# A change to a kernel

A Trainium2 kernel in raw Bass. Each change is traced through the code before it is run; then its result is given, and at the end why.

## The inputs

From the reference program:

~~~python
kernel_name = 'mk_gnn_resnorm_d4_gnn_r32_20a787'
~~~

The reference program's inputs, by name, type and shape:

~~~text
x: float32 [6250, 64]
src: int32 [100000]
dst: int32 [100000]
edge_attr_32: float32 [100000, 32]
edge_type_2: int32 [100000]
L0_gnn_relation_emb: float32 [2, 64]
L0_gnn_att_w: float32 [128, 1]
L0_gnn_att_b: float32 [1]
L0_gnn_W_w: float32 [64, 64]
L0_gnn_W_b: float32 [64]
L1_gnn_W_std: float32 [64, 64]
L1_gnn_a_src_std: float32 [64]
L1_gnn_a_dst_std: float32 [64]
L1_gnn_b_std: float32 [64]
L1_gnn_W_skip: float32 [128, 64]
L1_gnn_a_src_skip: float32 [64]
L1_gnn_a_dst_skip: float32 [64]
L1_gnn_b_skip: float32 [64]
L2_gnn_Wq: float32 [64, 64]
L2_gnn_bq: float32 [64]
L2_gnn_Wk: float32 [64, 64]
L2_gnn_bk: float32 [64]
L2_gnn_Wf: float32 [64, 64]
L2_gnn_bf: float32 [64]
L3_gnn_Wq: float32 [3, 64, 64]
L3_gnn_Wk: float32 [3, 64, 64]
L3_gnn_Wv: float32 [3, 64, 64]
L3_gnn_Wo: float32 [3, 64, 64]
L3_gnn_We: float32 [3, 32, 4]
L3_gnn_Wem: float32 [3, 160, 32]
L3_gnn_bem: float32 [3, 32]
L3_gnn_gn: float32 [3, 64]
L3_gnn_bn: float32 [3, 64]
L3_gnn_ge: float32 [3, 32]
L3_gnn_be: float32 [3, 32]
~~~

## The kernel

This version passes the check below. Parts that the changes do not touch are left out, as marked.

~~~python
from contextlib import ExitStack, contextmanager
import math
import numpy as np
import concourse.bass as bass
from concourse import mybir
F32 = mybir.dt.float32
I32 = mybir.dt.int32
BF16 = mybir.dt.bfloat16
F32R = mybir.dt.float32r
ALU = mybir.AluOpType
ACT = mybir.ActivationFunctionType
AX = mybir.AxisListType
# ... lines 13 to 16 left out
K = 28
CHUNKS = 28
KT = K * CHUNKS
EP = P * KT
LOOPS = CHUNKS // 2
BIG = 1.0e30
REP = 4
# ... lines 24 to 27 left out
class Link:
    def __init__(self, eng, sem, base=0):
        self.eng, self.sem, self.base, self.n = eng, sem, base, 0
    def __call__(self, ins):
        self.n += 1
        ins.then_inc(self.sem, 1)
        self.eng.wait_ge(self.sem, self.base + self.n)
# ... lines 35 to 47 left out
def views(piece, shapes):
    out, at = {}, 0
    for name, shape in shapes.items():
# ... lines 51 to 54 left out
        elif len(shape) == 4:
            ap = ap.rearrange("p (a b c) -> p a b c", b=shape[2], c=shape[3])
        elif len(shape) == 5:
# ... lines 58 to 102 left out
def edge_rows_after(dram, n):
    return dram[n:EP + n, :].rearrange("(p k) w -> p k w", p=P)
def offset(ap):
    return bass.IndirectOffsetOnAxis(ap=ap, axis=0)
# ... lines 107 to 121 left out
def start(nc, g, a):
    with phase(nc) as ph:
# ... lines 124 to 126 left out
        later.update(pairs)
        later["b_rows"] = ph.sbuf("b_rows", [P, 2, K, D])[:]
# ... lines 129 to 131 left out
        g.before, g.after = ph.sbuf("before", [P, P]), ph.sbuf("after", [P, P])
        ph.now = ph.block(drained=False)
        ready = prepare(nc, g, a, ph, banks, work, halves, later["b_rows"])
        layer0_edges(nc, g, a, ph, banks, later, ready)
def prepare(nc, g, a, ph, banks, tiles, halves, b_rows):
# ... lines 137 to 209 left out
    def _(gp):
# ... lines 211 to 216 left out
        for k in range(K):
            gp.indirect_dma_start(b_rows[:, 0, k, :], None, g.d_x[:, :],
# ... lines 219 to 221 left out
    def _(v):
# ... lines 223 to 238 left out
        with v.Fori(0, LOOPS) as t:
            for b in range(2):
                cols = bass.ds((2 * t + b) * K, K)
                v.wait_ge(s["onehot_used"][b], t + 1)
                nc.vector.tensor_tensor(lo_hot[:, b], iota_w[:], mid(lo_b[:, cols], P), ALU.is_equal)
                nc.vector.tensor_tensor(hi_hot[:, b], iota_w[:, 0:C, :], mid(hi_b[:, cols], C),
# ... lines 245 to 280 left out
        table_row(g.src[:, 0:KT], src_i[:], lo_i[:], lo_f[:], hi_f[:])
        link(nc.vector.memset(g.src[:, KT:], 0))
# ... lines 283 to 298 left out
        link(nc.vector.scalar_tensor_tensor(g.key[:], typ_i[:], float(NP), g.src[:, 0:KT], ALU.mult, ALU.add))
# ... lines 300 to 318 left out
    def _(pe):
# ... lines 320 to 323 left out
        with pe.Fori(0, LOOPS) as t:
# ... lines 325 to 347 left out
def layer0_edges(nc, g, a, ph, banks, tiles, ready):
# ... lines 349 to 353 left out
    s = ph.signals("pool_steps spread_link dve_link keys_f keys_turned pairs_ready  sums_copied "
                   "zeros_set b_turned x_spread seed_taken loaded shifted exp_done",
                   "b_loaded spread_done added0 added1 added2 added3 idx_ready pairs_used")
    b_rows, pairs, earlier, sums = (tiles[n] for n in "b_rows pairs earlier sums".split())
    b_f = ph.sbuf("b_f", [P, 2, D, K])
# ... lines 359 to 361 left out
    idx = ph.sbuf("idx", [P, 2, K], I32)
# ... lines 363 to 376 left out
    def _(sp):
# ... lines 378 to 380 left out
        with sp.Fori(0, LOOPS) as t:
            for b in range(2):
                cols = bass.ds((2 * t + b) * K, K)
                sp.wait_ge(s["b_turned"], 2 * t + b + 1)
                sp.dma_start(b_rows[:, 1 - b], edge_rows_after(g.d_b64, K)[:, cols, :]).then_inc(s["b_loaded"][1 - b], 16)
    @block.vector
    def _(v):
# ... lines 388 to 405 left out
        with v.Fori(0, LOOPS) as t:
            for b in range(2):
                chunk = 2 * t + b
                link = Link(v, s["dve_link"], chunk * LINKS)
                cols = bass.ds(chunk * K, K)
                v.wait_ge(s["pairs_used"][b], t + 1)
                nc.vector.tensor_copy(key_f[:, b], g.key[:, cols]).then_inc(s["keys_f"], 1)
# ... lines 413 to 419 left out
                v.wait_ge(s["b_turned"], chunk + 2)
                first = b_f[:, b, :, 0]
                link(nc.vector.scalar_tensor_tensor(first, g.seed[:, 0:D], g.same[:, bass.ds(chunk * K, 1)], first,
                                                    ALU.mult, ALU.add))
                for f0, f1 in SPREAD:
                    part = flat(b_f[:, b, f0:f1, :])
                    last = nc.vector.tensor_tensor_scan(part, ps_same[b][:, 0:MASK_ROWS * K], part, 0.0,
                                                        ALU.mult, ALU.add)
                last.then_inc(s["spread_done"][b], 1)
                v.wait_ge(s["spread_done"][b], t + 1)
                nc.vector.tensor_copy(g.seed[:, 0:D], b_f[:, b, :, K - 1]).then_inc(s["seed_taken"], 1)
# ... lines 431 to 442 left out
                nc.vector.tensor_copy(idx[:, b], idx_f[:]).then_inc(s["idx_ready"][b], 1)
                assert link.n == LINKS, link.n
    @block.tensor
    def _(pe):
        for b in range(2):
            pe.sem_inc(s["pairs_used"][b], 1)
        with pe.Fori(0, LOOPS) as t:
            for b in range(2):
# ... lines 451 to 461 left out
                pe.wait_ge(s["spread_done"][b], t + 1)
                pe.wait_ge(s["sums_copied"], chunk + 1)
                for i, (k0, k1) in enumerate(SG):
                    for k in range(k0, k1):
                        mm = nc.tensor.matmul(ps_sum[:, i, (k - k0) * D:(k - k0 + 1) * D],
                                              pairs[:, b, k, :], b_f[:, b, :, k], start=True, stop=True)
                mm.then_inc(s["pairs_used"][b], 1)
    @block.scalar
    def _(act):
        act.sem_inc(s["sums_copied"], 1)
        act.sem_inc(s["b_turned"], 1)
        def turn_b(chunk, b, loads):
            nc.scalar.copy(mask_rows(ps_same[b])[:, :, 1:], mid(g.same[:, bass.ds(chunk * K + 1, K - 1)], MASK_ROWS))
            act.wait_ge(s["b_loaded"][b], 16 * loads)
            nc.scalar.copy(b_f[:, b], b_rows[:, b].rearrange("p k f -> p f k")).then_inc(s["b_turned"], 1)
# ... lines 477 to 480 left out
        nc.scalar.copy(b_f[:, 0], b_rows[:, 0].rearrange("p k f -> p f k")).then_inc(s["b_turned"], 1)
        with act.Fori(0, LOOPS) as t:
            for b in range(2):
                act.wait_ge(s["pairs_used"][1 - b], t + b + 1)
                act.wait_ge(s["seed_taken"], 2 * t + b + 1)
                turn_b(2 * t + b + 1, 1 - b, t + 1)
# ... lines 487 to 493 left out
    def _(gp):
# ... lines 495 to 504 left out
        with gp.Fori(0, LOOPS) as t:
            for b in range(2):
                chunk = 2 * t + b
                gp.wait_ge(s["idx_ready"][b], t + 1)
                gp.wait_ge(s["sums_copied"], chunk + 2)
                for k in range(K):
# ... lines 511 to 516 left out
                    gp.indirect_dma_start(g.d_acc[r][:, :], offset(idx[:, b, k:k + 1]), sums[:, b, k, :], None,
                                          compute_op=ALU.add).then_inc(added[b][r], 16)
        for r in range(REP):
            for b in range(2):
                gp.wait_ge(added[b][r], 16 * (PER * LOOPS + 1))
# ... lines 522 to 525 left out
COLS = {"gat": 7}
PICKED = max(COLS.values())
AHEAD = 2
STEPS = AHEAD + CHUNKS
# ... lines 530 to 537 left out
def edge_tiles(kind, update=False, clear=None, **_):
    X = COLS.get(kind, 0)
    H = NH if kind == "multi" else 1
    R = D + 2 * H
    TW = {"gat": D + 2, "dot": 2 * D, "multi": 2 * D + DE if update else 2 * D}[kind]
    BW = {"gat": 1, "dot": D, "multi": D + DE if update else D}[kind]
    EW = DE if kind == "multi" else 1
    tiles = dict(b_rows=[P, K, BW], b_f=[P, 2, BW, K], values=[P, 2, R, K], state=[P, K, R],
                 prod=[P, K, D if kind != "gat" else 1], e_rows=[P, 2, K, EW],
                 e_T=[P, K // 4 if kind == "multi" else 1, P], sq=[P, K, EW],
                 zeros=[P, 96])
    tiles.update(mx=[D + H, P + 1], sm=[D + H, P + 1], fac=[D + H, 2, P])
    if kind == "multi":
        tiles.update(em_rows=[P, 1, K, EW], em_out=[P, K, EW])
    if X:
        tiles.update(found=[P, max(EARLY, X - EARLY), TW, SET])
    return dict(rows=[P, 2, K, TW]), tiles
class Picks:
    def __init__(self, nc, ph, kind, ahead):
        X = self.X = COLS[kind]
        self.ahead, self.first = ahead, AHEAD - ahead
        self.s = ph.signals("hot_link hot_made keys_loaded cols_done cols_taken pair_link pairs_made", prefix="pick_")
# ... lines 560 to 562 left out
def step_keys(g, X, step):
    return g.d_key[bass.ds((step - 1) * X * P, X * P)].partition_broadcast(P)
def load_first_keys(nc, g, sp, pk):
    sp.dma_start(pk.keys[:], step_keys(g, pk.X, pk.first + 1)).then_inc(pk.s["keys_loaded"], 16)
def one_hots(nc, g, act, pk, n, place, first=False):
    if not first:
        act.wait_ge(pk.s["cols_done"], pk.X * (n - 2))
    act.wait_ge(pk.s["keys_loaded"], 16 * n)
# ... lines 571 to 575 left out
    X = pk.X
# ... lines 577 to 592 left out
def edges(nc, g, ph, banks, rows, tiles, ready, kind, pk=None, a=None, update=False, clear=None, ahead=0):
# ... lines 594 to 596 left out
    table = {"gat": g.d_t66, "dot": g.d_t128, "multi": g.d_t160 if update else g.d_t128}[kind]
    TW = table.shape[1]
    v0 = TW - D if kind != "gat" else 0
    k0 = TW - 2 * D
    spread = {"gat": g.d_b1, "dot": g.d_b64, "multi": g.d_b96 if update else g.d_b64}[kind]
    BW = spread.shape[1]
    seed0 = D + 1 if kind == "gat" else 0
# ... lines 604 to 608 left out
    wide_rows = kind != "gat"
    MR = SPREAD_ROWS if wide_rows else 1
    PARTS = 1
# ... lines 612 to 620 left out
    X = COLS.get(kind, 0)
    KG = K - X
    s = ph.signals("pool_steps sp_steps we_read state_init dve_link logits_done exps_done loaded e_turned e_copied "
                   "we_product we_ready em_copied norm_filled pre_ready gelu_done centred squared var_ready rooted tail_saved "
                   "b_loaded b_turned spread_done mask_ready q_first q_done carried em_first em_spread factors_wide states_done states_turned zeros_set "
                   "states_half tails_wide tails_turned join_link tails_shifted tails_exp tails_joined tails_given stored "
                   "first_link",
                   "idx_ready e_loaded gathered rows_used e_ready e_stored em_loaded em_stored", "edge_")
    rows = rows["rows"]
    b_rows, b_f, values, state, prod, e_rows, e_T, sq, zeros = (
        tiles[n] for n in "b_rows b_f values state prod e_rows e_T sq zeros".split())
    idx = ph.sbuf("idx", [P, 2, K], I32)
    given = ph.sbuf("given", [P, FZ])
    carry = ph.sbuf("carry", [P, D]) if kind != "gat" else None
    maxima = ph.sbuf("maxima", [P, H, K + 1])
    logits = ph.sbuf("logits", [P, H, K])
    factors = ph.sbuf("factors", [P, 2, H, K])
    first_f = ph.sbuf("first_f", [P, H])
    stat = ph.sbuf("stat", [P, 2, K])
    if multi:
        w_cat = ph.sbuf("w_cat", [P, 16 + P])
        we_rows = ph.sbuf("we_rows", [P, K, NH])
        gs = ph.sbuf("gs", [P, 2, DE])
    prime = ph.sbuf("prime", [1, 5])
    wide = ph.sbuf("tail_maxima", [P, FZ])
    mx, sm, fac = (tiles[n] for n in "mx sm fac".split())
    if X:
        picks, keys, hot, member, found = pk.s, pk.keys[:], pk.hot, pk.member, tiles["found"]
        AH, AT = pk.ahead, pk.first
        ps_cols = [banks[:, i % RING, 0:SET * TW] for i in range(X)]
    ps_eT, ps_em, ps_both, ps_same, ps_w, ps_keep = (
        banks[:, 0], banks[:, 1:3], banks[:, 1:4], banks[:, 5, 256:], banks[:, 5], banks[:, 6:8])
    ps_q = banks[:, 4, 0:HEAD_ROWS * K]
    q_rows = ps_q.rearrange("p (f k) -> p f k", k=K)
    same_w = ps_same[:, 0:MR * K].rearrange("p (f k) -> p f k", k=K)
    weights = ps_w[:, 0:H * K].rearrange("p (h k) -> p h k", k=K)
    keep_z = ps_w[:, H * K:2 * H * K].rearrange("p (h k) -> p h k", k=K)
    keep = flat(ps_keep)[:, 0:(H * FR if multi else FR) * K].rearrange("p (f k) -> p f k", k=K)
    ps_t, ps_b = banks[:, 3, 0:2 * P], banks[:, 3, 2 * P:2 * P + 2 * FZ]
    THIRDS = [(i, q, min(q + 3, G4)) for i, q in enumerate(range(0, G4, 3))]
    def product(i, q0, q1):
        return ps_both[:, i, 0:(q1 - q0) * (16 + P)].rearrange("p (q x) -> p q x", x=16 + P)
    em_rows, em_out = (tiles[n] for n in ("em_rows", "em_out")) if multi else (None, None)
    norm = ps_em.rearrange("p a x -> p (a x)")[:, 0:K * DE].rearrange("p (k f) -> p k f", f=DE)
    def e_columns(b, q):
# ... lines 666 to 677 stand in the diff
            sp.dma_start(w_cat[:], a["w_cat"]).then_inc(s["loaded"], 16)
            if not update:
                sp.dma_start(g.d_em[EP:EP + K, :], g.d_edge[0:K, :]).then_inc(s["em_stored"][1], 16)
            if update:
                sp.dma_start(gs[:], a["e_norm"].partition_broadcast(P)).then_inc(s["loaded"], 16)
        for n in range(2, AH + 4 if X else 2):
            sp.wait_ge(picks["hot_made"], n - 1)
            sp.dma_start(keys, step_keys(g, X, n + AT)).then_inc(picks["keys_loaded"], 16)
        if clear is not None:
            sp.wait_ge(s["zeros_set"], 1)
        sp.wait_ge(ready["spread_done"], 16 * C)
        if update:
            sp.dma_start(em_rows[:, 0], edge_rows(g.d_em)[:, 0:K, :]).then_inc(s["em_loaded"][0], 16)
        for c in range(2):
            if c:
                sp.wait_ge(s["b_turned"], c)
            sp.dma_start(b_rows[:], edge_rows(spread)[:, c * K:c * K + K, :]).then_inc(s["b_loaded"], 16)
        def one(t, b, more):
            chunk = 2 * t + b
            cols = bass.ds(chunk * K, K)
            if multi:
                if update:
# ... lines 700 to 708 stand in the diff
            if X and more:
                sp.sem_inc(s["sp_steps"], 1)
                sp.wait_ge(picks["hot_made"], chunk + AH + 3)
                sp.dma_start(keys, step_keys(g, X, chunk + AH + 4 + AT)).then_inc(picks["keys_loaded"], 16)
            if clear is not None:
                sp.dma_start(edge_rows(clear)[:, cols, :], mid(zeros[:], K)).then_inc(s["e_stored"][b], 16)
            if kind == "dot":
                sp.dma_start(edge_rows(g.d_edge)[:, cols, :],
                             edge_rows(a["edge_pad"])[:, cols, :]).then_inc(s["e_stored"][b], 16)
        pairs(sp, one)
# ... lines 719 to 725 stand in the diff
    @block.gpsimd
    def _(gp):
        def gather(t, b, columns):
            gp.wait_ge(s["rows_used"][b], t + 1)
            gp.wait_ge(s["idx_ready"][b], t + 1)
            gp.sem_inc(s["pool_steps"], 1)
            for k in range(columns):
                gp.indirect_dma_start(rows[:, b, k, :], None, table[:, :],
                                      offset(idx[:, b, k:k + 1])).then_inc(s["gathered"][b], 16)
        if X:
            gather(0, 0, KG - X * AH)
            gather(0, 1, KG)
        with gp.Fori(1 if X else 0, LOOPS) as t:
            for b in range(2):
                gather(t, b, KG)
        gp.wait_ge(ready["spread_done"], 16 * C)
        gp.wait_ge(ready["seeded"], 16)
        gp.wait_ge(s["gathered"][0], 16 * (KG * LOOPS - (X * AH if X else 0)))
        gp.wait_ge(s["gathered"][1], 16 * KG * LOOPS)
    @block.scalar
    def _(act):
        def turn_e(n):
            for half, (q0, q1) in enumerate(HALVES):
                act.wait_ge(s["e_turned"], 2 * n + half + 1)
                nc.scalar.copy(flat(e_T[:, q0:q1, :]), ps_eT[:, 0:(q1 - q0) * P]).then_inc(s["e_copied"], 1)
        def widen_mask(start):
            nc.scalar.copy(same_w[:, :, 1:], mid(g.same[:, bass.ds(start + 1, K - 1)], MR)).then_inc(s["mask_ready"], 1)
        def copy_logits(chunk):
            act.wait_ge(s["we_product"], chunk + 1)
            for i, q0, q1 in THIRDS:
                cp = nc.scalar.copy(we_rows[:, 4 * q0:4 * q1, :].rearrange("p (q k) h -> p q (k h)", k=4),
                                    product(i, q0, q1)[:, :, 0:16])
            cp.then_inc(s["we_ready"], 1)
        def save_product(chunk, cols):
            act.wait_ge(s["em_stored"][0], 16 * (chunk + 1))
            for i, q0, q1 in THIRDS:
                cp = nc.scalar.copy(em_out[:, 4 * q0:4 * q1, :].rearrange("p (q k) f -> p q k f", k=4),
                                    product(i, q0, q1)[:, :, 16:].rearrange("p q (k f) -> p q k f", k=4))
            cp.then_inc(s["em_copied"], 1)
            act.wait_ge(s["em_copied"], chunk + 2)
            act.dma_start(edge_rows(g.d_em)[:, cols, :], em_out[:]).then_inc(s["em_stored"][0], 16)
        def turn_b(chunk, b):
            act.wait_ge(s["b_loaded"], 16 * (chunk + 1))
            nc.scalar.copy(b_f[:, b], b_rows[:].rearrange("p k f -> p f k")).then_inc(s["b_turned"], 1)
        act.dma_start(prime[0:1, 0:1], g.d_x[0:1, 0:1]).then_inc(s["stored"], 16)
        for n in range(2, AH + 3 if X else 2):
            one_hots(nc, g, act, pk, n, n % 2, n == 2)
            one_hots_end(nc, act, pk, n, n % 2)
        for b in range(2):
            if update:
                act.dma_start(prime[0:1, 2 + b:3 + b], g.d_x[0:1, 0:1]).then_inc(s["e_stored"][b], 16)
        if multi:
            act.dma_start(prime[0:1, 4:5], g.d_x[0:1, 0:1]).then_inc(s["em_stored"][0], 16)
        act.wait_ge(s["state_init"], 1)
        widen_mask(0)
        for b in range(2):
            turn_b(b, b)
# ... lines 783 to 789 stand in the diff
                turn_e(chunk)
            if update:
                act.wait_ge(s["pre_ready"], chunk + 1)
                nc.scalar.activation(norm, norm, ACT.Gelu_apprx_tanh).then_inc(s["gelu_done"], 1)
                act.wait_ge(s["centred"], chunk + 1)
                nc.scalar.activation(sq[:], norm, ACT.Square).then_inc(s["squared"], 1)
                act.wait_ge(s["var_ready"], chunk + 1)
                nc.scalar.activation(stat[:, 1], stat[:, 1], ACT.Sqrt).then_inc(s["rooted"], 1)
# ... lines 798 to 804 stand in the diff
                copy_logits(chunk)
            if X and more:
                one_hots(nc, g, act, pk, chunk + AH + 3, (b + AH + 1) % 2)
            act.wait_ge(s["logits_done"], chunk + 1)
            nc.scalar.activation(weights, factors[:, 1], ACT.Exp)
            if multi:
                nc.scalar.activation(keep_z[:, :, 1:], factors[:, 0, :, 1:], ACT.Exp)
            nc.scalar.activation(first_f[:], factors[:, 0, :, 0], ACT.Exp).then_inc(s["exps_done"], 1)
            for h in range(H):
                wide = nc.scalar.activation(keep[:, h * FR:(h + 1) * FR, 1:], mid(factors[:, 0, h, 1:], FR), ACT.Exp)
            wide.then_inc(s["factors_wide"], 1)
            if multi:
# ... lines 817 to 829 stand in the diff
            act.wait_ge(s["states_done"], chunk + 1)
            nc.scalar.copy(state[:, :, FA:], values[:, b, FA:, :].rearrange("p f k -> p k f")).then_inc(s["states_turned"], 1)
            act.wait_ge(s["states_turned"], chunk + 3)
            act.dma_start(edge_rows(states)[:, cols, :], state[:]).then_inc(s["stored"], 16)
        pairs(act, one)
        act.wait_ge(s["tails_shifted"], 1)
        nc.scalar.activation(flat(fac[:]), flat(fac[:]), ACT.Exp).then_inc(s["tails_exp"], 1)
        act.wait_ge(s["stored"], 16 * (CHUNKS + 1))
        for b in range(2):
            if update:
                act.wait_ge(s["e_stored"][b], 16 * (LOOPS + 1))
        if multi:
            act.wait_ge(s["em_stored"][0], 16 * (CHUNKS + 1))
    @block.tensor
    def _(pe):
        def columns(n, place, first=False):
            pe.wait_ge(picks["hot_made"], n)
            for i in range(X):
                if i >= RING:
                    pe.wait_ge(picks["cols_taken"], X * (n - 1) + i - RING + 1)
                elif not first:
                    last_user = max(x for x in range(X) if x % RING == i)
                    pe.wait_ge(picks["cols_taken"], X * (n - 2) + last_user + 1)
                for j in range(SETS):
                    for part in range(2):
                        mm = nc.tensor.matmul(ps_cols[i], hot[:, place, i, j, :], flat(g.pair[:, part, j]),
                                              start=(j, part) == (0, 0), stop=(j, part) == (SETS - 1, 1))
                mm.then_inc(picks["cols_done"], 1)
        if X:
            pe.wait_ge(picks["pairs_made"], SETS)
            columns(1, 1, True)
            for n in range(2, AH + 3):
                columns(n, n % 2)
            with pe.Fori(0, LOOPS - 1) as t:
                for b in range(2):
                    columns(2 * t + b + AH + 3, (b + AH + 1) % 2)
        def join_tails():
            pe.wait_ge(s["tails_wide"], 1)
            if multi:
                pe.wait_ge(s["em_copied"], CHUNKS + 1)
            nc.tensor.transpose(ps_t[0:FZ, 0:P], g.tail[:, 0:FZ], g.ident[:])
            nc.tensor.transpose(ps_t[0:FZ, P:2 * P], wide[:], g.ident[:]).then_inc(s["tails_turned"], 1)
            pe.wait_ge(s["tails_joined"], 1)
            nc.tensor.transpose(ps_b[:, 0:FZ], sm[:, 0:P], g.ident[0:FZ, 0:FZ])
# ... lines 874 to 877 left out
        pe.wait_ge(s["loaded"], 16 * (2 if update else 1))
        def turn(n, b):
            for half, (q0, q1) in enumerate(HALVES):
# ... lines 881 to 885 left out
                mm.then_inc(s["e_turned"], 1)
        def sums(chunk, b, round_):
            pe.wait_ge(s["em_copied"], chunk + 1)
            pe.wait_ge(s["em_spread"], chunk + 1)
            for i, (q0, q1) in enumerate(HALVES):
                nc.tensor.matmul(ps_em[:, i, 0:(q1 - q0) * P], g.ident[:],
                                 b_f[:, b, D:D + DE, 4 * q0:4 * q1].rearrange("p f k -> p k f"), start=True, stop=False)
            pe.wait_ge(s["em_loaded"][0], 16 * (chunk + 1))
# ... lines 894 to 902 left out
        with pe.Fori(0, LOOPS) as t:
            for b in range(2):
                chunk = 2 * t + b
                if update:
# ... lines 907 to 920 left out
    LINKS = {"gat": 6, "dot": 12, "multi": 17 if update else 11}[kind] + (3 if X else 0)
    @block.vector
    def _(v):
        def take(n, buf, at, i0, i1, link):
# ... lines 925 to 927 left out
            for i in range(i0, i1):
                v.wait_ge(picks["cols_done"], X * (n - 1) + i + 1)
                nc.vector.tensor_tensor(found[:, i - i0], ps_cols[i].rearrange("p (w c) -> p w c", c=SET),
                                        mid(member[:, i], TW), ALU.mult).then_inc(picks["cols_taken"], 1)
            v.wait_ge(picks["cols_taken"], X * (n - 1) + i1)
            link(nc.vector.tensor_reduce(rows[:, buf, at + i0:at + i1, :], found[:, 0:i1 - i0], AX.X, ALU.add))
        for b in range(2):
            nc.vector.tensor_copy(idx[:, b], g.src[:, b * K:b * K + K]).then_inc(s["idx_ready"][b], 1)
        for b in range(2):
            v.sem_inc(s["rows_used"][b], 1)
        if not X:
            v.wait_ge(ready["spread_done"], 16 * C)
# ... lines 940 to 953 left out
        if update:
            v.wait_ge(s["loaded"], 32)
        def spread_value(chunk, b, start, before):
            v.wait_ge(s["b_turned"], chunk + 1)
            first = b_f[:, b, :, 0]
            nc.vector.scalar_tensor_tensor(first, before, g.same[:, bass.ds(start, 1)], first,
                                           ALU.mult, ALU.add).then_inc(s["spread_done"], 1)
            v.wait_ge(s["spread_done"], 2 * chunk + 1)
            v.wait_ge(s["mask_ready"], chunk + 1)
            part = flat(b_f[:, b])
            nc.vector.tensor_tensor_scan(part, ps_same[:, 0:K], part, 0.0, ALU.mult, ALU.add).then_inc(s["spread_done"], 1)
        def first_q(chunk, b):
            v.wait_ge(s["b_turned"], chunk + 1)
            v.wait_ge(s["carried"], chunk + 1)
            first = b_f[:, b, 0:D, 0]
            nc.vector.scalar_tensor_tensor(first, carry[:], g.same[:, bass.ds(chunk * K, 1)], first,
# ... lines 970 to 972 left out
        def spread_q(b, i):
            for f0 in range(0, HEAD_ROWS, MR):
                last = nc.vector.tensor_tensor_scan(ps_q[:, f0 * K:(f0 + MR) * K], ps_same[:, 0:MR * K],
                                                    flat(b_f[:, b, i * HEAD_ROWS + f0:i * HEAD_ROWS + f0 + MR, :]),
                                                    0.0, ALU.mult, ALU.add)
            return last
        def product_q(G, i):
            f0, f1 = i * HEAD_ROWS, (i + 1) * HEAD_ROWS
            nc.vector.tensor_tensor(prod[:, :, f0:f1], G[:, :, k0 + f0:k0 + f1],
                                    q_rows.rearrange("p f k -> p k f"), ALU.mult)
            return nc.vector.tensor_copy(carry[:, f0:f1], q_rows[:, :, K - 1])
        def first_em(chunk, b, before):
            v.wait_ge(s["b_turned"], chunk + 1)
            first = b_f[:, b, D:, 0]
            nc.vector.scalar_tensor_tensor(first, before, g.same[:, bass.ds(chunk * K, 1)], first,
                                           ALU.mult, ALU.add).then_inc(s["em_first"], 1)
        def spread_em(chunk, b):
            v.wait_ge(s["em_first"], chunk + 1)
            v.wait_ge(s["mask_ready"], chunk + 1)
            for f0 in range(D, BW, MR):
                part = flat(b_f[:, b, f0:f0 + MR, :])
                last = nc.vector.tensor_tensor_scan(part, ps_same[:, 0:MR * K], part, 0.0, ALU.mult, ALU.add)
            last.then_inc(s["em_spread"], 1)
        if X:
            link = Link(v, s["first_link"])
            for n in range(1, AH + 1):
                at = KG - X * (AH + 1 - n)
                take(n, 0, at, 0, EARLY, link)
                take(n, 0, at, EARLY, X, link)
            take(AH + 1, 0, KG, 0, EARLY, link)
            v.wait_ge(ready["spread_done"], 16 * C)
            v.wait_ge(ready["seeded"], 16)
        if wide_rows:
            nc.vector.tensor_copy(carry[:], g.seed[:, 0:D]).then_inc(s["carried"], 1)
        else:
            spread_value(0, 0, 0, g.seed[:, seed0:seed0 + BW])
        if update:
            first_em(0, 0, g.seed[:, D:BW])
            spread_em(0, 0)
        if X:
            take(AH + 1, 0, KG, EARLY, X, link)
        def one(t, b, more):
            chunk = 2 * t + b
            link = Link(v, s["dve_link"], chunk * LINKS)
            G, B, V = rows[:, b], b_f[:, b].rearrange("p f k -> p k f"), values[:, b]
            cut_c = g.cut[:, bass.ds(chunk * K, K)]
# ... lines 1019 to 1031 stand in the diff
                link(spread_q(b, 1))
                v.wait_ge(s["gelu_done"], chunk + 1)
                v.wait_ge(s["e_loaded"][b], 16 * (t + 1))
                link(nc.vector.tensor_tensor(norm, norm, e, ALU.add))
                link(nc.vector.tensor_reduce(stat[:, 0], norm, AX.X, ALU.add))
                nc.vector.scalar_tensor_tensor(norm, bc(stat[:, 0], DE), -1.0 / DE, norm,
                                               ALU.mult, ALU.add).then_inc(s["centred"], 1)
                link(product_q(G, 1))
                v.wait_ge(s["squared"], chunk + 1)
                link(nc.vector.tensor_reduce(stat[:, 1], sq[:], AX.X, ALU.add))
                nc.vector.tensor_scalar(stat[:, 1], stat[:, 1], 1.0 / DE, 1e-5, ALU.mult, ALU.add).then_inc(s["var_ready"], 1)
                v.wait_ge(s["centred"], chunk + 1)
                link(nc.vector.tensor_tensor(norm, norm, mid(gs[:, 0], K), ALU.mult))
                v.wait_ge(s["rooted"], chunk + 1)
                link(nc.vector.reciprocal(stat[:, 1], stat[:, 1]))
                link(nc.vector.tensor_tensor(norm, norm, bc(stat[:, 1], DE), ALU.mult))
# ... lines 1048 to 1054 stand in the diff
                    if i:
                        spread = spread_q(b, i)
                        if i == NH - 1:
                            spread.then_inc(s["q_done"], 1)
                            v.wait_ge(s["q_done"], chunk + 1)
                        else:
                            link(spread)
                    copied = product_q(G, i)
                    if i < NH - 1:
                        link(copied)
                copied.then_inc(s["carried"], 1)
                v.wait_ge(s["carried"], chunk + 2)
                link(nc.vector.tensor_reduce(logits[:].rearrange("p h k -> p k h"),
                                             prod[:].rearrange("p k (h d) -> p k h d", h=H), AX.X, ALU.add))
                if kind == "dot":
                    link(nc.vector.scalar_tensor_tensor(logits[:, 0], logits[:, 0], 0.2, logits[:, 0],
                                                        ALU.mult, ALU.max))
            if multi:
                v.wait_ge(s["we_ready"], chunk + 1)
                nc.vector.scalar_tensor_tensor(logits[:], logits[:], 0.25, we_rows[:].rearrange("p k h -> p h k"),
                                               ALU.mult, ALU.add).then_inc(s["we_read"], 1)
                v.wait_ge(s["we_read"], chunk + 2)
            for h in range(H):
                last = nc.vector.tensor_tensor_scan(maxima[:, h, 1:], cut_c, logits[:, h], maxima[:, h, 0:1],
                                                    ALU.add, ALU.max)
            link(last)
            nc.vector.tensor_tensor(factors[:, 1], logits[:], maxima[:, :, 1:], ALU.subtract)
            link(nc.vector.tensor_tensor(factors[:, 0], maxima[:, :, 0:K], mid(cut_c, H), ALU.add))
            nc.vector.tensor_tensor(factors[:, 0], factors[:, 0], maxima[:, :, 1:], ALU.subtract).then_inc(s["logits_done"], 1)
            v.wait_ge(s["logits_done"], chunk + 1)
            v.wait_ge(s["states_turned"], chunk + 1)
            nc.vector.tensor_copy(V[:, FZ:R, :], maxima[:, :, 1:])
            nc.vector.tensor_copy(maxima[:, :, 0:1], maxima[:, :, K:K + 1])
            v.wait_ge(s["exps_done"], chunk + 1)
            nc.vector.tensor_copy(V[:, D:FZ, :], weights)
            nc.vector.tensor_tensor(V[:, 0:D, :].rearrange("p (h d) k -> p h d k", h=H),
                                    G[:, :, v0:v0 + D].rearrange("p k (h d) -> p h d k", h=H),
                                    weights.unsqueeze(2).to_broadcast([P, H, HF, K]),
# ... lines 1093 to 1099 stand in the diff
                                    before[:, 0:D].rearrange("p (h d) -> p h d", h=H),
                                    bc(first_f[:], HF), ALU.mult)
            link(nc.vector.tensor_tensor(given[:, D:FZ], before[:, D:FZ], first_f[:], ALU.mult))
            v.wait_ge(s["rows_used"][b], t + 2)
            link(nc.vector.tensor_tensor(V[:, 0:FZ, 0], V[:, 0:FZ, 0], given[:], ALU.add))
            v.wait_ge(s["factors_wide"], chunk + 1)
            if multi:
                nc.vector.tensor_tensor_scan(flat(V[:, D:FZ, :]), flat(keep_z), flat(V[:, D:FZ, :]), 0.0,
                                             ALU.mult, ALU.add)
            for f0, f1, m in SCANS:
                last = nc.vector.tensor_tensor_scan(flat(V[:, f0:f1, :]), flat(keep[:, m:m + f1 - f0, :]),
                                                    flat(V[:, f0:f1, :]), 0.0, ALU.mult, ALU.add)
                if f1 == FA:
                    last.then_inc(s["states_half"], 1)
            last.then_inc(s["states_done"], 1)
            v.wait_ge(s["states_done"], chunk + 1)
            if X and (more or b == 0):
                take(chunk + AH + 2, 1 - b, KG, EARLY, X, link)
            assert link.n == LINKS or not more, (kind, update, link.n)
        pairs(v, one)
        nc.vector.memset(mx[:, 0:1], -BIG)
        nc.vector.memset(sm[:, 0:1], 0.0)
        nc.vector.tensor_copy(g.tail[:, 0:R], values[:, 1, :, K - 1])
        widen_maxima(nc, wide, values[:, 1, FZ:R, K - 1], D, H).then_inc(s["tails_wide"], 1)
        link = Link(v, s["join_link"])
        v.wait_ge(s["tails_wide"], 1)
        v.wait_ge(s["tails_turned"], 1)
        link(nc.vector.tensor_tensor_scan(mx[:, 1:], g.pass_cut[0:FZ, :], ps_t[0:FZ, P:2 * P], mx[:, 0:1],
                                          ALU.add, ALU.max))
        nc.vector.tensor_tensor(fac[:, 1], ps_t[0:FZ, P:2 * P], mx[:, 1:], ALU.subtract)
        link(nc.vector.tensor_tensor(fac[:, 0], mx[:, 0:P], g.pass_cut[0:FZ, :], ALU.add))
        nc.vector.tensor_tensor(fac[:, 0], fac[:, 0], mx[:, 1:], ALU.subtract).then_inc(s["tails_shifted"], 1)
        v.wait_ge(s["tails_exp"], 1)
        link(nc.vector.tensor_tensor(fac[:, 1], fac[:, 1], ps_t[0:FZ, 0:P], ALU.mult))
        nc.vector.tensor_tensor_scan(sm[:, 1:], fac[:, 0], fac[:, 1], sm[:, 0:1], ALU.mult, ALU.add).then_inc(s["tails_joined"], 1)
        v.wait_ge(s["tails_given"], 1)
        link(nc.vector.tensor_copy(g.given[:, 0:2 * FZ], ps_b))
PART_BUFS = 2
TURNS = ((0, 4), (4, GC))
assert C == NG * GC and GC <= 8
def node_tiles(kind, width=D, extra=False, w_o=None, out_w=0, out=None, **_):
    R = D + 2 * (NH if kind == "multi" else 1)
    summing = kind == "sum"
    tiles = dict(agg=[P, C, D], part=[P, PART_BUFS if summing else 1, 2, REP, GC * D if summing else 1],
# ... lines 1144 to 1149 left out
def nodes(nc, g, ph, banks, turned, tiles, kind, rows=None, bias=None, gelu=False, renew=False, w_o=None, h_norm=None, copy=None,
          store=None,
          width=D, weights=None, from_sbuf=False, extra=False, out_w=0, out=None, tables=(),
          spread=None, seed=None, pk=None):
# ... lines 1154 to 1157 left out
    gat, multi, summing = kind == "gat", kind == "multi", kind == "sum"
    norm = renew or not gat
# ... lines 1160 to 1162 left out
    PARTS, BUFS = 2 * REP, PART_BUFS
# ... lines 1164 to 1178 left out
    s = ph.signals("dve_link scanned tails_exp boundary written loaded ones_set shifted "
                   "exp_done summed gelu_done mixed activated var_ready rooted normed turned turn_copied stored "
                   "multiplied result_copied tabled spread_done seeded "
# ... lines 1182 to 1201 left out
    fresh = rows[:, :, width - D:width] if gat and not renew else agg
    block = ph.now
    @block.sync
    def _(sp):
        for src, dst in ((w_o, w_o_sb), (None if from_sbuf else weights, w_sb)):
            if src is not None:
                sp.dma_start(dst[:], src).then_inc(s["loaded"], 16)
        for src, dst in ((h_norm, gs), (bias, bias_sb)):
            if src is not None:
                sp.dma_start(dst[:], src.partition_broadcast(P)).then_inc(s["loaded"], 16)
# ... lines 1212 to 1245 left out
    def _(v):
# ... lines 1247 to 1265 left out
        def finish(j):
            cols = slice(*groups[j])
            v.wait_ge(s[f"collected{j}"], 16 * (PARTS if summing else GC))
            if summing:
# ... lines 1270 to 1272 left out
                for ty in range(2):
                    by_node = sums[:, ty, 0].rearrange("p (c f) -> p c f", f=D)
                    last = nc.vector.tensor_tensor(by_node, by_node, bc(g.attention[:, ty, cols], D), ALU.mult)
                link(last)
                nc.vector.tensor_tensor(agg[:, cols, :].rearrange("p c f -> p (c f)"), sums[:, 0, 0],
                                        sums[:, 1, 0], ALU.add).then_inc(s["summed"], 1)
                return
            if not gat:
                if j:
                    v.wait_ge(s["summed"], j)
                link(nc.vector.tensor_scalar(rec[:], st[:, cols, D:D + H], 1e-9, None, ALU.add))
                link(nc.vector.reciprocal(rec[:], rec[:]))
                for h in range(H):
                    w = D // H
                    last = nc.vector.tensor_tensor(agg[:, cols, h * w:(h + 1) * w],
                                                   st[:, cols, h * w:(h + 1) * w], bc(rec[:, :, h], w), ALU.mult)
                last.then_inc(s["summed"], 1)
                return
            h, m, z = g.proj, st[:, cols, 65], st[:, cols, 64]
            link(nc.vector.tensor_tensor(ls[:, 0], h[:, cols, 64], h[:, cols, 65], ALU.add))
# ... lines 1293 to 1301 left out
            nc.vector.tensor_tensor(own[:], h[:, cols, 0:D], bc(share[:, 1], D), ALU.mult)
            link(nc.vector.tensor_tensor(tmp, st[:, cols, 0:D], bc(share[:, 0], D), ALU.mult))
            link(nc.vector.tensor_tensor(own[:], own[:], tmp, ALU.add))
            nc.vector.tensor_tensor(fresh[:, cols, :], own[:], mid(bias_sb[:], GC), ALU.add).then_inc(s["summed"], 1)
        def normalise(j, n=0):
            cols = slice(*groups[j])
            target = (g.h if multi and n == 0 else g.x)[:, cols, :]
            if n:
                v.wait_ge(s["normed"], norms * j + n)
                add = g.h[:, cols, :]
            elif summing:
                v.wait_ge(s["activated"], j + 1)
                add = agg[:, cols, :]
            elif multi:
                v.wait_ge(s["mixed"], j + 1)
                add = ps_mix[:, 0:GC * D].rearrange("p (c f) -> p c f", f=D)
            else:
                v.wait_ge(s["summed"], j + 1)
                add = fresh[:, cols, :]
# ... lines 1321 to 1334 left out
            if copy is not None:
                v.wait_ge(s["normed"], j + 1)
                link(nc.vector.tensor_copy(copy[:, cols, :], target))
# ... lines 1338 to 1357 left out
    def _(act):
# ... lines 1359 to 1366 left out
        def functions(j):
            cols = slice(*groups[j])
            if gat:
                act.wait_ge(s["shifted"], j + 1)
                nc.scalar.activation(flat(share[:]), flat(share[:]), ACT.Exp).then_inc(s["exp_done"], 1)
            if gelu:
                act.wait_ge(s["summed"], j + 1)
                nc.scalar.activation(fresh[:, cols, :], fresh[:, cols, :], ACT.Gelu).then_inc(s["gelu_done"], 1)
# ... lines 1375 to 1409 left out
    def _(pe):
# ... lines 1411 to 1414 left out
        for p, (step, j) in enumerate(order):
            src, src_T, w = turned_rows(step, j)
            ready = "summed" if step == "mix" else "normed" if norm else "gelu_done"
            pe.wait_ge(s[ready], j + 1)
            for i, (k0, k1) in enumerate(TURNS):
                if p:
                    pe.wait_ge(s["turn_copied"], 2 * p - 1 + i)
                for k in range(k0, k1):
                    mm = nc.tensor.transpose(ps_turn[i][0:w, (k - k0) * P:(k - k0 + 1) * P],
                                             src[:, j * GC + k, :], g.ident[:])
                mm.then_inc(s["turned"], 1)
            pe.wait_ge(s["turn_copied"], 2 * p + 2)
            if step == "mix":
                if j and summing:
                    pe.wait_ge(s["activated"], j)
                elif j:
# ... lines 1431 to 1445 left out
    def _(gp):
# ... lines 1447 to 1458 left out
        if out_w:
            d, f0, f1 = spread
            for j, (c0, c1) in enumerate(groups):
                gp.wait_ge(s["result_copied"], NB * (j + 1))
                for c in range(c0, c1):
                    gp.indirect_dma_start(d[:, :], offset(g.idx_first[:, c:c + 1]),
                                          out[:, c, f0:f1], None).then_inc(s["spread_done"], 16)
# ... lines 1466 to 1472 left out
        wide, chunk = ph.shared("wide", *[f for _, f in (node_tiles(**node), edge_tiles(**edge) if edge else ({}, {}))])
# ... lines 1474 to 1481 left out
def build(nc, a, out):
    g = Graph()
    with ExitStack() as ctx:
# ... lines 1485 to 1494 left out
        g.src = sb("src", [P, KT + 2 * K], I32)
# ... lines 1496 to 1515 left out
        with scratch(nc, "proj", [P, C, D + 2]) as proj, scratch(nc, "pair", [P, 2, SETS, D + 2, SET], F32R) as pair:
            g.proj, g.pair = proj, pair
            gat = dict(out=proj, out_w=D + 2, from_sbuf=True, tables=[(g.d_t66, 0, D + 2)],
                       spread=(g.d_b1, D + 1, D + 2), seed=(g.d_t66, D + 2))
            std = dict(gat, weights=g.gat_w[0:D, 1, :])
            layer(nc, g, dict(kind="sum", rows=g.x, w_o=a["l0_w"], **std), dict(kind="gat", ahead=0))
            with nc.Fori(0, 3):
                layer(nc, g, dict(kind="gat", rows=g.h, bias=a["b_std"], gelu=True, **std), dict(kind="gat", ahead=2))
            layer(nc, g, dict(kind="gat", rows=g.xh, bias=a["b_std"], gelu=True, width=2 * D,
                              **dict(gat, weights=g.gat_w[:, 0, :])), dict(kind="gat", clear=g.d_b96, ahead=2))
            layer(nc, g, dict(kind="gat", rows=g.x, bias=a["b_skip"], renew=True, weights=a["l2_w"], extra=True,
                              out_w=3 * D, tables=[(g.d_t128, 0, 2 * D), (g.d_q64, 2 * D, 3 * D)],
                              spread=(g.d_b64, 2 * D, 3 * D), seed=(g.d_q64, D)), dict(kind="dot", a=a))
        layer(nc, g, dict(kind="dot", rows=g.x, copy=g.h, weights=a["l3_w0"], extra=True, out_w=192,
                          tables=[(g.d_t128, 0, 128), (g.d_q64, 128, 192)], spread=(g.d_b64, 128, 192),
                          seed=(g.d_q64, D)), dict(kind="multi", a=w_edges(0)))
        with nc.Fori(0, 2) as i:
            layer(nc, g, dict(kind="multi", rows=g.h, w_o=a["w_o"][i], h_norm=a["h_norm"][i], weights=a["l3_w"][i + 1],
                              extra=True, out_w=256, tables=[(g.d_t160, 0, 160), (g.d_q96, 160, 256)],
                              spread=(g.d_b96, 160, 256), seed=(g.d_q96, 96)),
                  dict(kind="multi", a=w_edges(i + 1), update=True))
        layer(nc, g, dict(kind="multi", w_o=a["w_o"][2], h_norm=a["h_norm"][2], store=out))
_OUT = ((N, D), "float32")
def lay_out(x, src, dst, edge_attr_32, edge_type_2, L0_gnn_relation_emb, L0_gnn_att_w, L0_gnn_att_b, L0_gnn_W_w,
# ... lines 1540 to 1571 left out
    return {
        "x_pad": padded(x, (NP, D)),
        "dst_ext": np.stack([ids[p * KT:p * KT + KT + 2] for p in range(P)]),
        "src_pad": padded(src, (EP,), NP - 1).reshape(P, KT),
# ... lines 1576 to 1599 left out
~~~

## The check

Each version is built for the chip and then run in the instruction-level simulator with its race detector on. The run must end, and the outputs must be finite and agree with the reference within bounds. A version can fail by a data race, a semaphore race, a deadlock, NaN or inf, wrong values, a read of memory that it has not written, or a refusal by the build. The simulator fills memory that was never written with NaN and refuses most reads of bytes that still belong to an earlier tile.

## Change 1, to the kernel above

~~~diff
--- before.py
+++ after.py
@@ -666,12 +666,11 @@
         return e_rows[:, b, 4 * q:4 * q + 4, :].rearrange("p k f -> p (k f)")
     block = ph.now
     def pairs(eng, body):
-        with eng.Fori(0, LOOPS - 1 if X else LOOPS) as t:
+        with eng.Fori(0, LOOPS - 1) as t:
             for b in range(2):
                 body(t, b, True)
-        if X:
-            for b in range(2):
-                body(LOOPS - 1, b, False)
+        for b in range(2):
+            body(LOOPS - 1, b, False)
     @block.sync
     def _(sp):
         if multi:
@@ -700,9 +699,10 @@
                     sp.wait_ge(s["e_stored"][b], 16 * (t + 1))
                 sp.sem_inc(s["sp_steps"], 1)
                 sp.dma_start(e_rows[:, b], edge_rows(g.d_edge)[:, cols, :]).then_inc(s["e_loaded"][b], 16)
-            sp.wait_ge(s["b_turned"], chunk + 2)
-            sp.dma_start(b_rows[:], edge_rows_after(spread, 2 * K)[:, cols, :]).then_inc(s["b_loaded"], 16)
-            if update:
+            if more:
+                sp.wait_ge(s["b_turned"], chunk + 2)
+                sp.dma_start(b_rows[:], edge_rows_after(spread, 2 * K)[:, cols, :]).then_inc(s["b_loaded"], 16)
+            if update and (more or b == 0):
                 sp.sem_inc(s["sp_steps"], 1)
                 sp.wait_ge(s["norm_filled"], chunk + 1)
                 sp.dma_start(em_rows[:, 0], edge_rows_after(g.d_em, K)[:, cols, :]).then_inc(s["em_loaded"][0], 16)
@@ -719,7 +719,7 @@
         if multi and not update:
             sp.wait_ge(s["em_stored"][1], 16)
         if update:
-            sp.wait_ge(s["em_loaded"][0], 16 * (CHUNKS + 1))
+            sp.wait_ge(s["em_loaded"][0], 16 * CHUNKS)
         if kind == "dot" or clear is not None:
             for b in range(2):
                 sp.wait_ge(s["e_stored"][b], 16 * LOOPS)
@@ -783,7 +783,7 @@
         def one(t, b, more):
             chunk = 2 * t + b
             cols = bass.ds(chunk * K, K)
-            if not wide_rows:
+            if not wide_rows and (more or b == 0):
                 act.wait_ge(s["spread_done"], (PARTS + 1) * (chunk + 1))
                 widen_mask((chunk + 1) * K)
             if multi and not update:
@@ -798,7 +798,7 @@
                 turn_e(chunk)
                 act.wait_ge(s["e_ready"][b], t + 1)
                 act.dma_start(edge_rows(g.d_edge)[:, cols, :], e_rows[:, b]).then_inc(s["e_stored"][b], 16)
-            if wide_rows:
+            if wide_rows and (more or b == 0):
                 act.wait_ge(s["q_done"], chunk + 1)
                 widen_mask((chunk + 1) * K)
             if multi:
@@ -817,13 +817,14 @@
                 save_product(chunk, cols)
             if X and more:
                 one_hots_end(nc, act, pk, chunk + AH + 3, (b + AH + 1) % 2)
-            if wide_rows:
-                act.wait_ge(s["q_done"], chunk + 1)
-            else:
-                act.wait_ge(s["spread_done"], (PARTS + 1) * (chunk + 1) + 1)
-            if update:
-                act.wait_ge(s["em_first"], chunk + 2)
-            turn_b(chunk + 2, b)
+            if more:
+                if wide_rows:
+                    act.wait_ge(s["q_done"], chunk + 1)
+                else:
+                    act.wait_ge(s["spread_done"], (PARTS + 1) * (chunk + 1) + 1)
+                if update:
+                    act.wait_ge(s["em_first"], chunk + 2)
+                turn_b(chunk + 2, b)
             act.wait_ge(s["stored"], 16 * (chunk + 1))
             act.wait_ge(s["states_half"], chunk + 1)
             nc.scalar.copy(state[:, :, 0:FA], values[:, b, 0:FA, :].rearrange("p f k -> p k f"))
@@ -1019,13 +1020,14 @@
             if wide_rows:
                 first_q(chunk, b)
                 link(spread_q(b, 0))
-                if update:
+                if update and (more or b == 0):
                     v.wait_ge(s["em_spread"], chunk + 1)
                     first_em(chunk + 1, 1 - b, b_f[:, b, D:, K - 1])
             else:
                 v.wait_ge(s["spread_done"], 2 * (chunk + 1))
             v.wait_ge(s["gathered"][b], 16 * (KG * (t + 1) - (X * AH if X and b == 0 else 0)))
-            nc.vector.tensor_copy(idx[:, b], g.src[:, bass.ds((chunk + 2) * K, K)]).then_inc(s["idx_ready"][b], 1)
+            if more:
+                nc.vector.tensor_copy(idx[:, b], g.src[:, bass.ds((chunk + 2) * K, K)]).then_inc(s["idx_ready"][b], 1)
             if update:
                 e = e_rows[:, b]
                 link(product_q(G, 0))
@@ -1048,7 +1050,8 @@
                 nc.vector.tensor_tensor(e, norm, mid(gs[:, 1], K), ALU.add).then_inc(s["e_ready"][b], 1)
             if kind == "gat":
                 link(nc.vector.tensor_tensor(logits[:, 0], G[:, :, D], B[:, :, 0], ALU.add))
-                spread_value(chunk + 1, 1 - b, (chunk + 1) * K, b_f[:, b, :, K - 1])
+                if more or b == 0:
+                    spread_value(chunk + 1, 1 - b, (chunk + 1) * K, b_f[:, b, :, K - 1])
                 link(nc.vector.scalar_tensor_tensor(logits[:, 0], logits[:, 0], 0.2, logits[:, 0], ALU.mult, ALU.max))
             else:
                 for i in range(0 if not update else 2, NH):
@@ -1093,7 +1096,7 @@
                                     ALU.mult).then_inc(s["rows_used"][b], 1)
             if X and (more or b == 0):
                 take(chunk + AH + 2, 1 - b, KG, 0, EARLY, link)
-            if update:
+            if update and (more or b == 0):
                 spread_em(chunk + 1, 1 - b)
             before = values[:, 1 - b, 0:FZ, K - 1]
             nc.vector.tensor_tensor(given[:, 0:D].rearrange("p (h d) -> p h d", h=H),
~~~

### Trace

1. Hunks in order.
- `pairs`: `Fori(0, LOOPS - 1)` for every kind, and the two last bodies (chunks 26 and 27, `more=False`) are peeled for every kind. Before, only kinds with `X` (gat) were peeled.
- SP: the wait on `b_turned` and the `b_rows` load go under `more`; the `em_rows` load goes under `update and (more or b == 0)`.
- SP end: the `em_loaded[0]` wait drops to `16 * CHUNKS`.
- Act: `widen_mask` (bank 5, `mask_ready`) is skipped for chunk 27, in both its forms.
- Act: `turn_b(chunk + 2, b)` and its waits are skipped for chunks 26 and 27.
- DVE: `first_em`, the `idx` refill, `spread_value` and `spread_em` are skipped at the end.

2. Counts of `b_loaded` and `b_turned`. SP issues 2 loads ahead and 26 in the loop, 28 in all. Act turns 0 and 1, then chunk+2 for chunks 0 to 25, so `b_turned` ends at 28. The largest waiters are `spread_value(27)`, `first_q(27)` and `first_em(27)`, each at 28. All are met.

3. Mask. `widen_mask(0)` gives 1 and chunks 0 to 26 give 27 more, so `mask_ready` ends at 28. `spread_value(27)` and `spread_em(27)`, both issued in chunk 26, wait for 28. Gat's Act waits for `spread_done` 54 in chunk 26, and `spread_value(0)` to `spread_value(26)` give 54. At chunk 27 DVE waits for 56, which `spread_value(27)` reaches in chunk 26. These agree.

4. Indices. `idx_ready[b]` starts at 1 and gets 13 more (t = 0 to 12), so 14. The last gather, t = 13, waits for 14. The `gathered` wait before the refill is kept. No hang here.

5. Update's extra loads. `em_loaded[0]` gets one load ahead and one each in chunks 0 to 26, so 16 * 28, which is the new end wait. `sums(27)` waits for 16 * 28 and for `em_spread` 28; `spread_em` runs for 0 to 27, so 28. Lines 907 to 920, where PE calls `sums`, are left out, but the printed waits fit `chunk + 1`.

6. Links. The removed DVE calls use their own semaphores, not `link`, except that `take` is unchanged. So chunk 26 still makes `LINKS` links and chunk 27's base `27 * LINKS` is reached.

7. Bank 5 in chunk 27: does dropping `widen_mask(28)` lose an order between Act and DVE? Act's `weights` write waits for `logits_done` 28, which DVE raises after the last `spread_q`, itself waited through `q_done`. Bank 5 stays ordered. Banks 1 to 3 in `copy_logits` hang on `we_product`. The tail's bank 3 waits for `tails_wide` and, for multi, `em_copied` 29 (1 + 28 if the count starts at 1, as `act.wait_ge(s["em_copied"], chunk + 2)` implies).

8. Now each removed wait, for what else leaned on it. SP's `sp.wait_ge(s["b_turned"], chunk + 2)` is removed in chunks 26 and 27. What follows it on SP in program order is the next chunk's `sp.dma_start(e_rows[:, b], edge_rows(g.d_edge)[:, cols, :])`. In front of that load stands `sp.wait_ge(s["e_stored"][b], 16 * (t + 1))`, but only under the printed `if update:`. For multi without update (`kind="multi", a=w_edges(0)`) the load has no wait of its own.

9. What held `e_rows` before, for multi without update? `e_rows` has two slots. The load of chunk c overwrites chunk c-2. SP at chunk c-1 waited for `b_turned` c+1, which is the increment of `turn_b(c)`. Act issues that in `one(c-2)`, after `turn_e(c-2)`, which waits for `e_turned` 2(c-2)+2, that is, for PE's transposes out of `e_rows`. So the chain PE read, `e_turned`, Act, `b_turned`, SP, load was closed by the `b_rows` wait alone.
 Trip c = 2: SP in chunk 1 waits for `b_turned` 3, raised in `one(0)` after `turn_e(0)`. Slot 0 is free.
 Trip c = 14: `b_turned` 15, raised in `one(12)` after `turn_e(12)`. Closed.
 Trip c = 26, first peeled: the last wait was in chunk 25, `b_turned` 27, raised in `one(24)` after `turn_e(24)`. Slot 0 is free.

10. Trip c = 27. In chunk 26 `more` is False, so SP does not wait for `b_turned` 28, and `turn_b(27)`'s increment in `one(25)` goes unheard. Between the `e_rows[:, 0]` load of chunk 26 and the `e_rows[:, 1]` load of chunk 27 there is only `sp.sem_inc`: the `update` block, the `X` block, `clear` (None here) and the `dot` block are all off. The last thing known to SP is `b_turned` 27, from `one(24)`. `turn_e(25)` comes in `one(25)`, later on Act. So nothing printed orders PE's `turn(25)` read of `e_rows[:, 1]` before the DMA that overwrites it with chunk 27.

11. Could another chain carry it? `turn_b(26)` in `one(24)` follows `copy_logits(24)`, which waits for `we_product` 25 from PE. That would help only if PE turned chunk 25 before the product of 24; lines 907 to 920 are left out, and the printed Act order (`turn_e(chunk)` and then `copy_logits(chunk)`) suggests turn and product of the same chunk together. Even the arrival of chunk 25's own load is not known to SP, so two loads into slot 1 may be in flight at once. The Trainium skill's DMA page says two DMAs through the same queue are not ordered, and that a semaphore shared by two DMAs in flight can fill early; `e_loaded[1]` is now in that state too.

12. Dot has no `e_rows` load, gat neither, and update keeps `e_stored`. The fault is confined to multi without update, which runs once, and it lies on every schedule as a missing order.

13. Weighing. All counts close, so no hang is expected. The one thing lost is the `b_turned` wait that also guarded `e_rows` reuse. The DMA write of chunk 27 into `e_rows[:, 1]` against PE's read of chunk 25 is unordered. The semaphore side effect on `e_loaded[1]` ranks second, wrong values third. The forecast is a data race on `e_rows`. The remaining doubt is the left-out PE loop.

Verdict before the run: it fails with a data race (chance of passing: 12 in 100).

### Result

The version failed with a semaphore race.

~~~text
SemaphoreRace: Pool (I-3860) clears semaphore 152:pick_keys_loaded from 464 to 0 but is not ordered after these increments of it, which may then land after it:
  SP (I-2505) (incremented it to 464)
~~~

## Trying a fix

Pool's clear of `pick_keys_loaded` lacks an order after SP's increment to 464. With `ahead=0` SP issues 1 first load, 2 for `n` = 2 and 3, and 26 under `X and more`: 29, and 16 * 29 = 464. `one_hots` stops at `n` = 28, which is 448, so nobody waits for the last load. Before, SP's `b_rows` loads of chunks 26 and 27 followed it, and Act waited for them in `turn_b`; their strongly ordered increments vouched for the earlier one. The new `if more:` removes both loads. SP needs a closing wait for 16 * (CHUNKS + AH + 1), which also fits `ahead=2` (31 loads). The same `if more:` dropped the `b_turned` 28 wait, which likely guarded `e_rows[:, 1]` in multi without update; it is restored for chunk 26.

~~~diff
--- before.py
+++ after.py
@@ -700,6 +700,7 @@
                 sp.sem_inc(s["sp_steps"], 1)
                 sp.dma_start(e_rows[:, b], edge_rows(g.d_edge)[:, cols, :]).then_inc(s["e_loaded"][b], 16)
+            if more or b == 0:
+                sp.wait_ge(s["b_turned"], chunk + 2)
             if more:
-                sp.wait_ge(s["b_turned"], chunk + 2)
                 sp.dma_start(b_rows[:], edge_rows_after(spread, 2 * K)[:, cols, :]).then_inc(s["b_loaded"], 16)
             if update and (more or b == 0):
@@ -721,4 +722,6 @@
         if update:
             sp.wait_ge(s["em_loaded"][0], 16 * CHUNKS)
+        if X:
+            sp.wait_ge(picks["keys_loaded"], 16 * (CHUNKS + AH + 1))
         if kind == "dot" or clear is not None:
             for b in range(2):
~~~

The closing wait counts every key load, 464 or 496, so SP reaches the end of the phase only after the last increment. The restored wait asks for `b_turned` 28, which `turn_b(27)` reaches from a load issued in chunk 25, so neither wait should hang. The remaining risk is another completion that the dropped loads used to vouch for, or a race in a later layer that this message hid. The printed end counts otherwise close, so a pass is likelier than not. Chance of passing: 80 in 100.

The patched version passed the check.

The pass confirms that observing the last key load orders the clear; the patched version was not run on a chip. This is a cure and keeps the peeling. The `b_turned` hunk was not tested alone, and its `e_rows` purpose rests partly on left-out PE lines, as "likely" says. It applies to every kind, though no printed line of gat, dot or update shows a need for it.

## Why change 1 failed

A semaphore may be cleared only after every earlier increment of it is ordered before the clear; the rule is the message's own. Before the change, the observed end of a later DMA on SP likely stood in for the missing wait in the checker. The Trainium skill's DMA page says only the full count means that all data landed. A chip could see late increments after the clear, but two chunks of work lie between; not run.

The trace in hindsight. Step 2 counted `b_loaded` and `b_turned` to their last wait but never `keys_loaded`, though `sp.dma_start(keys, step_keys(g, X, chunk + AH + 4 + AT))` stands in the printed kernel a few lines below the hunk that guards the `b_rows` load. Step 8 asked what leaned on the removed wait and followed only the next `e_rows` load; it never weighed the removed DMA.

Step 12 is right that gat has no `e_rows` load, but its "The fault is confined to multi without update" and step 13's "The one thing lost is the `b_turned` wait" are false: they took gat as clean without a count of its `keys_loaded`. Step 13's "All counts close" left `keys_loaded` out. Setting the number of key loads against the largest `n` in `act.wait_ge(pk.s["keys_loaded"], 16 * n)` would have shown the unobserved load.

The `e_rows` race of steps 8 to 11 is supported by the printed lines but was not the reported failure: the message is from a gat phase with `ahead=0`, which the first `layer` call runs before any multi phase. No run tested it alone. In the patched version SP again waits for the turn that Act issues after `turn_e(25)`, so the printed chain is closed.

To carry over. When a change drops the last prefetches of a loop, count for each semaphore on that DMA queue the increments against the largest wait: a surplus load that only a dropped later DMA covered then needs another order before the semaphore is cleared, such as its own wait.
